# A change to a kernel

A Trainium2 kernel in Tile for eight cores. Each change is traced through the code before it is run; then its result is given, and at the end why.

## The inputs

From the reference program:

~~~python
kernel_name = 'mk_adaln_d2_jaxref_r8_0a9a56'
~~~

The reference program's inputs, by name, type and shape, before any split over the cores:

~~~text
L0_attn_x: bfloat16 [4, 512, 128]
L0_attn_Wqkv: bfloat16 [384, 128]
L0_attn_Wout: bfloat16 [128, 128]
L0_attn_bout: bfloat16 [128]
L0_ffn_rms_w: bfloat16 [128]
L0_ffn_gate_w: bfloat16 [8, 128]
L0_ffn_W1: bfloat16 [8, 128, 512]
L0_ffn_b1: bfloat16 [8, 512]
L0_ffn_W2: bfloat16 [8, 512, 128]
L0_ffn_b2: bfloat16 [8, 128]
L0_c: bfloat16 [4, 128]
L0_wmod: bfloat16 [128, 768]
L1_attn_past_states: bfloat16 [2, 1, 256, 128]
L1_attn_Wq: bfloat16 [128, 128]
L1_attn_bq: bfloat16 [128]
L1_attn_Wk: bfloat16 [128, 128]
L1_attn_bk: bfloat16 [128]
L1_attn_Wv: bfloat16 [128, 128]
L1_attn_bv: bfloat16 [128]
L1_attn_Wo: bfloat16 [128, 128]
L1_attn_bo: bfloat16 [128]
L1_attn_Wrq: bfloat16 [128, 128]
L1_attn_brq: bfloat16 [128]
L1_attn_Wrk: bfloat16 [128, 128]
L1_attn_brk: bfloat16 [128]
L1_attn_Wrv: bfloat16 [128, 128]
L1_attn_brv: bfloat16 [128]
L1_attn_Wg: bfloat16 [256, 128]
L1_attn_bg: bfloat16 [128]
L1_ffn_Wg: bfloat16 [128, 8]
L1_ffn_W1: bfloat16 [8, 128, 512]
L1_ffn_W3: bfloat16 [8, 128, 512]
L1_ffn_W2: bfloat16 [8, 512, 128]
L1_c: bfloat16 [4, 128]
L1_wmod: bfloat16 [128, 768]
~~~

## The kernel

This version passes the check below. Parts that the changes do not touch are left out, as marked.

~~~python
import contextlib
import numpy as np
import concourse.bass as bass
import concourse.tile as tile
from concourse import mybir
from concourse.libnrt import (
    PhysicalAddress,
    get_dma_mask_from_physical,
    logical_to_physical_core_id,
)
F32 = mybir.dt.float32
BF = mybir.dt.bfloat16
FH = mybir.dt.float16
ALU = mybir.AluOpType
ACTF = mybir.ActivationFunctionType
AX = mybir.AxisListType
SCALE = 8.0 ** -0.5
NEG = -1.0e30
def input_shard_spec():
    b = ("core_a", "core_b")
    return {
        "L0_attn_x": (b, None, None),
        "L0_c": (b, None),
        "L1_c": (b, None),
    }
# ... lines 26 to 29 left out
    def add(name, a):
        nonlocal off
        a = np.asarray(a, np.float32)
        cols[name] = (off, a.shape[1])
        parts.append(a)
        off += a.shape[1]
# ... lines 36 to 53 left out
def kernel(tc, ins, outs):
    nc = tc.nc
    out = outs[0]
    V, S, G, T = nc.vector, nc.scalar, nc.gpsimd, nc.tensor
    common, cols, percore = _tables()
    groups = [list(range(8))]
    NCOM = common.shape[1]
    com_d = nc.inline_tensor(common, name="com_tab")
    per_d = nc.inline_tensor(percore, name="per_tab")
    pid = nc.partition_id()
    par = pid % 2
    st = contextlib.ExitStack()
    with st:
        wp = st.enter_context(tc.sbuf_pool(name="w", bufs=1))
        sp = st.enter_context(tc.sbuf_pool(name="s", bufs=2))
# ... lines 69 to 72 left out
        def bmx():
            return pmx.tile([128, 512], F32, name="mx")
        def bex():
            return pex.tile([128, 512], F32, name="ex")
        def misc(dt=F32):
            return pm.tile([128, 512 if dt == F32 else 1024], dt, name="misc")
        x0 = ins["L0_attn_x"]
        SY = nc.sync
        def load(name, shape, ap, eng=None, dt=BF):
            t = wp.tile(shape, dt, name=name)
            (eng or SY).dma_start(out=t[:], in_=ap)
            return t
        def col(name, v, eng=None):
            return load(name, [128, 1], v.rearrange("(d o) -> d o", o=1), eng)
        xf = load("xf", [128, 4, 128], x0[0].rearrange("(t p) d -> p t d", p=128))
        com = load("com", [128, NCOM], com_d[:, :], S, F32)
# ... lines 89 to 94 left out
        gatew = load("gatew", [8, 128], ins["L0_ffn_gate_w"][:, :])
        bout_bc = load("bout_bc", [128, 128], ins["L0_attn_bout"].rearrange("(o d) -> o d", o=1).to_broadcast([128, 128]))
        rmsw = col("rmsw", ins["L0_ffn_rms_w"])
        past = load("past", [128, 4, 128], ins["L1_attn_past_states"].rearrange("q b (t p) d -> p (q b t) d", p=128))
# ... lines 99 to 108 left out
        b1p = wp.tile([128, 512], BF, name="b1p")
        b2p = wp.tile([128, 1024], BF, name="b2p")
        biasq = wp.tile([128, 2, 512], BF, name="biasq")
        mpl_s, mpl_r, mpad = [], [], []
        for blk in range(2):
            a = wp.tile([128, 4, 4, 32], FH, name=f"mpls{blk}")
            V.memset(a[:], 0.0)
            mpl_s.append(a)
            a = wp.tile([128, 4, 4, 32], FH, name=f"mplr{blk}")
            V.memset(a[:], 0.0)
            mpl_r.append(a)
            a = wp.tile([128, 128], FH, name=f"mpad{blk}")
            V.memset(a[:], 0.0)
            mpad.append(a)
        pts = [wp.tile([128, 512], FH, name=f"pt{i}") for i in range(8)]
        pt_n = [0]
        def next_pt(kind):
            pt_n[0] += 1
            return pts[pt_n[0] % 4 + 4 * kind] if kind < 2 else pts[pt_n[0] % 8]
        va0 = wp.tile([128, 4, 16, 17], FH, name="va0")
        var = wp.tile([128, 4, 16, 17], FH, name="var")
        va1 = wp.tile([128, 4, 16, 17], FH, name="va1")
# ... lines 131 to 133 left out
        mh = wp.tile([128, 8], F32, name="mh")
        G.memset(mh[:], -0.5)
        kz0 = wp.tile([128, 16, 512], FH, name="kz0")
        kzr = wp.tile([128, 16, 512], FH, name="kzr")
        for i in range(4):
            G.memset(kz0[:, 4 * i:4 * i + 4].rearrange("p a b -> p (a b)").bitcast(F32), 0.0)
        zero = wp.tile([128, 1], F32, name="zero")
        V.memset(zero[:], 0.0)
        for i, t in enumerate(pts):
            if i < 4:
                V.memset(t[:].rearrange("p (a k) -> p a k", a=2)[:, :, 0:64], 0.0)
            else:
                V.memset(t[:, 0:64], 0.0)
        w1 = load("w1", [128, 8, 512], ins["L0_ffn_W1"].rearrange("e d f -> d e f"))
        w2 = load("w2", [128, 8, 4, 128], ins["L0_ffn_W2"].rearrange("e (f c) d -> f e c d", c=4))
        SY.dma_start(out=b1p[0:8, :], in_=ins["L0_ffn_b1"][:, :])
        f1 = load("f1", [128, 8, 512], ins["L1_ffn_W1"].rearrange("e d f -> d e f"))
        def tab(name):
            o, n = cols[name]
            return com[:, o:o + n]
        hT1 = wp.tile([128, 2, 2, 128], FH, name="hT1")
        hTp = wp.tile([128, 2, 2, 128], FH, name="hTp")
        every = wp.tile([128, 8, 256], BF, name="every")
        S.activation(every[:].rearrange("p a b -> p (a b)").bitcast(F32), com[:, 0:1].to_broadcast([128, 1024]), ACTF.Copy, scale=0.0)
        cc = st.enter_context(tc.collective(replica_groups=groups, shared_outs=[hTp[:], every[:]], sems=3))
        sem_x = cc.sems[0:2]
        sem_g = cc.sems[2]
        idf = tab("ident")
        idb = wp.tile([128, 128], BF, name="idb")
        V.tensor_copy(idb[:], idf)
        sgq, sgk, aug, iota8, hm = tab("sgq"), tab("sgk"), tab("aug"), tab("iota8"), tab("hm")
        acopy = lambda o, i: S.activation(o, i, ACTF.Copy)
        idh = wp.tile([128, 128], FH, name="idh")
        acopy(idh[:], idf)
        hmb = wp.tile([128, 4, 128], FH, name="hmb")
        acopy(hmb[:], hm.unsqueeze(2).to_broadcast([128, 4, 128]))
        mkb = wp.tile([128, 64], BF, name="mkb")
        mqb = wp.tile([128, 256], BF, name="mqb")
        e0 = wp.tile([128, 128], BF, name="e0")
        def rstd(ms_ap, n, eps, nm):
            r = sp.tile([128, n], F32, name=f"r{n}{nm}")
            v = sp.tile([128, n], F32, name=f"v{n}{nm}")
            V.tensor_scalar(v[:], ms_ap, eps, None, ALU.add)
            G.tensor_tensor(r[:], v[:], mh[:, 0:n], ALU.pow)
            return r
        def stats(aps, nm):
            n = len(aps)
            bs = sp.tile([128, n, 6], F32, name=f"bs{n}{nm}")
            mv = sp.tile([128, n, 2], F32, name=f"mv{n}{nm}")
            for i, a in enumerate(aps):
                V.bn_stats(bs[:, i], a)
                V.bn_aggr(mv[:, i], bs[:, i])
            return mv
        def lnorm(dst_list, aps, nm):
            mv = stats(aps, nm)
            r = rstd(mv[:, :, 1], len(aps), 1e-5, nm)
            if nm == "a":
                G.tensor_scalar(one[:], r[:, 0:1], 0.0, 1.0, ALU.mult, ALU.add)
            for i, a in enumerate(aps):
                V.tensor_scalar(dst_list[i], a, mv[:, i, 0:1], r[:, i:i + 1], ALU.subtract, ALU.mult)
        one = wp.tile([128, 1], F32, name="one")
        zf = wp.tile([128, 4, 128], F32, name="zf")
        lnorm([zf[:, i] for i in range(4)], [xf[:, i] for i in range(4)], "a")
        gcopy = lambda o, i: G.tensor_scalar(o, i, one[:], None, ALU.mult)
        gcopy(mqb[:], per[:, 64:320])
        gcopy(mkb[:], per[:, 0:64])
        gzero = lambda o: gcopy(o, zero[:].to_broadcast([128, o.shape[1]]))
        gzero(b2p[:].bitcast(F32))
        gzero(biasq[:].rearrange("p a b -> p (a b)").bitcast(F32))
        SY.dma_start(out=b2p[0:1, :], in_=ins["L0_ffn_b2"].rearrange("(o e) d -> o (e d)", o=1))
        for i, n in enumerate(("bq", "brq")):
            for r in range(3):
                SY.dma_start(out=biasq[0:1, i].rearrange("p (h z) -> p h z", z=32)[:, :, 8 * r:8 * r + 8],
                             in_=ins["L1_attn_" + n].rearrange("(o h e) -> o h e", o=1, e=8))
        def mods(ct, wm, nm):
            sg = sp.tile([128, 1], F32, name="sg")
            S.activation(sg[:], ct[:], ACTF.Tanh, scale=0.5)
            sc = sp.tile([128, 1], F32, name="sc")
            hc = sp.tile([128, 1], F32, name="hc")
            V.tensor_scalar(hc[:], ct[:], 0.5, None, ALU.mult)
            V.scalar_tensor_tensor(sc[:], sg[:], 1.0, hc[:], ALU.add, ALU.mult)
            s3 = wp.tile([128, 3], BF, name="s3" + nm)
            rs = sp.tile([128, 1], F32, name="rs_")
# ... lines 217 to 224 left out
            mt = wp.tile([128, 6], F32, name="mt" + nm)
# ... lines 226 to 231 left out
            mr = wp.tile([128, 6 - s0, 128], F32, name="mr" + nm)
# ... lines 233 to 236 left out
            def clampg(g, n, neg=-0.25):
                a = sp.tile([128, n], F32, name=f"cga{n}")
                b = sp.tile([128, n], F32, name=f"cgb{n}")
                V.tensor_scalar(b[:], g, neg, None, ALU.min)
                V.scalar_tensor_tensor(a[:], g, 0.25, b[:], ALU.max, ALU.subtract)
                V.scalar_tensor_tensor(a[:], g, 0.0, a[:], ALU.is_ge, ALU.mult)
                V.tensor_tensor(g, a[:], b[:], ALU.add)
# ... lines 244 to 247 left out
            def finish():
                pos = wp.tile([128, 1], F32, name="pos")
                V.tensor_scalar(pos[:], hf[:, 256:257], 0.0, 1.0, ALU.mult, ALU.add)
                neg = wp.tile([128, 1], F32, name="neg")
                V.tensor_scalar(neg[:], pos[:], -0.25, None, ALU.mult)
                V.tensor_scalar(mr[:, 2], mr[:, 2], pos[:], None, ALU.add)
                clampg(mr[:, 0], 128, neg[:])
                clampg(mr[:, 3], 128, neg[:])
            return mt, mr, finish
        mt0, mr0, mods0_end = mods(c0, wmod0, "0")
        def replicate(name, src, eng):
            t = wp.tile([128, 4, 4, 32], BF, name=name)
            G.memset(t[:, :, :, 24:32], 0.0)
            for r in range(3):
                eng(t[:, :, :, 8 * r:8 * r + 8], src.rearrange("p (g j e) -> p g j e", g=4, j=4))
            return t
        def trps(src, n=128):
            ps = misc(BF)
            T.transpose(ps[:, 0:n], src, idb[0:n, 0:n])
            return ps[:, 0:n]
        wq0 = replicate("wq0", trps(wqkv[:, 0]), acopy)
        wk0 = replicate("wk0", trps(wqkv[:, 1]), acopy)
        wv0 = wp.tile([128, 128], BF, name="wv0")
        acopy(wv0[:], trps(wqkv[:, 2]))
        woutT = wp.tile([128, 128], F32, name="woutT")
        acopy(woutT[:], trps(wout[:]))
        gwT = wp.tile([128, 8], F32, name="gwT")
        acopy(gwT[:], trps(gatew[:], 8))
        gcopy(e0[:], tab("e0"))
        e2 = wp.tile([128, 128], BF, name="e2")
# ... lines 278 to 282 left out
        wo1 = wp.tile([128, 128], F32, name="wo1")
        gcopy(wo1[:], wl["Wo"][:])
        wgt = wp.tile([128, 8], F32, name="wgt")
# ... lines 286 to 288 left out
        def ksplit(dst, ps, p):
            n = ps.shape[1]
            t = sp.tile([128, 512], FH, name="kst")
            S.activation(t[:, 0:n], ps, ACTF.Identity, bias=aug[:, p:p + 1])
            V.scalar_tensor_tensor(dst, t[:, 0:n], sgk[:, p:p + 1], ps, ALU.mult, ALU.add)
        def vsplit(va, kb, n, ps):
            v = ps.rearrange("p (k h e) -> p k h e", k=n, h=16)
            for k in range(n):
                S.activation(va[:, kb + k, :, 0:8], v[:, k], ACTF.Copy)
                V.tensor_tensor(va[:, kb + k, :, 8:16], v[:, k], va[:, kb + k, :, 0:8], ALU.subtract)
        def qsplit(ps):
            t = sp.tile([128, 512], FH, name="qst")
            S.activation(t[:], ps, ACTF.Copy)
            q = sp.tile([128, 4, 128], FH, name="qs")
            V.scalar_tensor_tensor(q[:].rearrange("p g q -> p (g q)"), t[:], sgq[:, 0:1], ps, ALU.mult, ALU.add)
            return q
        def qmask(q):
            m = sp.tile([128, 4, 4, 128], FH, name="qm")
            for g in range(2):
                V.tensor_tensor(m[:, g], q[:, g].unsqueeze(1).to_broadcast([128, 4, 128]), hmb[:], ALU.mult)
            for j in range(4):
                S.activation(m[:, 2:4, j], q[:, 2:4], ACTF.Copy, scale=hm[:, j:j + 1])
            return m[:].rearrange("p g j q -> p (g j) q")
        def attn_half(st_, ks, blk):
            qs, qm = st_["q"], st_["qm"]
            mpl = mpl_s[blk]
            cq = sp.tile([128, 4, 128], FH, name="cq")
            st_["cq"] = cq
            mh2 = sp.tile([128, 2, 4, 4], F32, name="mh2")
            for hf_ in range(2):
                for un in range(8):
                    b = bmx()
                    g, j = un // 2, 2 * un % 4
                    for i in range(2):
                        T.matmul(b[:, 256 * i:256 * i + 256], qm[:, 2 * un + i], ks[:, g, 256 * hf_:256 * hf_ + 256], start=True, stop=True)
                    V.tensor_reduce(mh2[:, hf_, g, j:j + 2], b[:].rearrange("p (a t) -> p a t", a=2), AX.X, ALU.max, negate=True)
                    if hf_ and un % 4 == 3:
                        V.tensor_tensor(mpl[:, g - 1:g + 1, :, 24], mh2[:, 0, g - 1:g + 1], mh2[:, 1, g - 1:g + 1], ALU.min)
                        max_rows(mpl, g, cq, qs)
                    yield
        def max_rows(mpl, g, cq, qs):
            mps = misc()
            for i, k in enumerate((g - 1, g)):
                T.matmul(mps[:, i * 128:(i + 1) * 128], mpl[:, k].rearrange("p j z -> p (j z)"), idh[:], start=True, stop=True)
            V.tensor_tensor(cq[:, g - 1:g + 1], mps[:, 0:256].rearrange("p (g q) -> p g q", q=128), qs[:, g - 1:g + 1], ALU.add)
        def attn_max(st_, qa, ka, P, causal, blk):
            qs = st_["q"]
            mpl = (mpl_s if P == 1 else mpl_r)[blk]
            cq = sp.tile([128, 4, 128], FH, name="cq")
            st_["cq"] = cq
            small = causal and blk == 0
            for un in range(8 if small else 16):
                b = bmx()
                if small:
                    for i in range(2):
                        h = 2 * un + i
                        T.matmul(b[:, 256 * i:256 * i + 256], idb[:], mqb[:], start=True, stop=False)
                        T.matmul(b[:, 256 * i:256 * i + 256], qa(h), ka(h)[:, 0:256], start=False, stop=True)
                    h0, n = 2 * un, 2
                else:
                    h0, n = un, 1
                    if causal:
                        T.matmul(b[:, 256:512], idb[:], mqb[:], start=True, stop=False)
                        T.matmul(b[:, 256:512], qa(h0), ka(h0)[:, 256:512], start=False, stop=True)
                        T.matmul(b[:, 0:256], qa(h0), ka(h0)[:, 0:256], start=True, stop=True)
                    else:
                        T.matmul(b[:], qa(h0), ka(h0), start=True, stop=True)
                g, j = h0 // 4, h0 % 4
                if P == 2:
                    V.tensor_reduce(mpl[:, g, j, 24:26], b[:].rearrange("p (q t) -> p q t", q=2), AX.X, ALU.max, negate=True)
                else:
                    V.tensor_reduce(mpl[:, g, j:j + n, 24], b[:].rearrange("p (a t) -> p a t", a=n), AX.X, ALU.max, negate=True)
                if (h0 + n) % 8 == 0:
                    max_rows(mpl, g, cq, qs)
                yield
        def attn_exp(key, st_, kz, va, P, causal, blk):
            cq = st_["cq"]
            t1 = sp.tile([128, 2, 2, 16, 8], F32, name="t1")[:, 0:P]
            small = causal and blk == 0
            kind = (0 if small else 1) if causal else 2
            for p in range(P):
                ot = po.tile([128, 512], F32, name="o")
                o = ot[:, 0:272].rearrange("p (h e) -> p h e", h=16)
                pend = []
                for un in range(8 if small or P == 2 else 16):
                    if small:
                        pcs = [(256 * i + 128 * s, 2 * un + i, 1 - s, 64 * (1 - s)) for i in range(2) for s in range(2)]
                    elif causal:
                        pcs = [(128 * s, un, 3 - s, 64 * (s == 0)) for s in range(4)]
                    elif P == 2:
                        pcs = [(256 * i + 128 * s, 2 * un + i, 2 * p + s, 0) for i in range(2) for s in range(2)]
                    else:
                        pcs = [(128 * s, un, s, 0) for s in range(4)]
                    b = bex()
                    for c_, h, kb, q0 in pcs:
                        diag = causal and kb >= (0 if small else 2)
                        T.matmul(b[:, c_ + q0:c_ + 128], kz[:, h, kb * 128:(kb + 1) * 128], cq[:, h // 4, q0:128], start=True, stop=not diag)
                        if diag:
                            T.matmul(b[:, c_ + q0:c_ + q0 + 64], idb[:], mkb[:], start=False, stop=True)
                    pt = next_pt(kind)
                    if small:
                        v = lambda t: t[:].rearrange("p (a k) -> p a k", a=2)[:, :, 64:256]
                    elif causal:
                        v = lambda t: t[:, 64:512]
                    else:
                        v = lambda t: t[:]
                    S.activation(v(pt), v(b), ACTF.Exp, scale=SCALE)
                    def pv(pcs=pcs, pt=pt):
                        hs_ = [x[1] for x in pcs]
                        for k, (c_, h, kb, q0) in enumerate(pcs):
                            T.matmul(o[:, h], pt[:, c_:c_ + 128], va[:, kb, h], start=(k == 0 or hs_[k - 1] != h),
                                     stop=(k == len(pcs) - 1 or hs_[k + 1] != h))
                    pend.append(pv)
                    if len(pend) > 2:
                        pend.pop(0)()
                    yield
                for f_ in pend:
                    f_()
                rc = sp.tile([128, 16], F32, name="rc")
                V.reciprocal(rc[:], o[:, :, 16])
                V.tensor_tensor(t1[:, p].rearrange("p l h e -> p h l e"), o[:, :, 0:16].rearrange("p h (l e) -> p h l e", l=2),
                                rc[:].unsqueeze(2).unsqueeze(3).to_broadcast([128, 16, 2, 8]), ALU.mult)
                yield
            ps = misc()
            n = 2 * P
            tv = t1.rearrange("p a l h e -> p (a l) (h e)")
            for k in range(n):
                T.matmul(ps[:, 0:128], tv[:, k], idf, start=(k == 0), stop=(k == n - 1))
            st_["c"] = ps[:, 0:128]
            yield
        tp = misc()
        for i in range(4):
            T.transpose(tp[:, i * 128:(i + 1) * 128], zf[:, i], idf)
        hf = wp.tile([128, 512], F32, name="hf")
        hTs = wp.tile([128, 2, 512], FH, name="hTs")
        for c_ in (slice(0, 256), slice(256, 512)):
            S.activation(hTs[:, 0, c_], tp[:, c_], ACTF.Identity, scale=mt0[:, 1:2], bias=mt0[:, 0:1])
            V.tensor_scalar(hf[:, c_], tp[:, c_], mt0[:, 1:2], mt0[:, 0:1], ALU.mult, ALU.add)
            V.tensor_tensor(hTs[:, 1, c_], hf[:, c_], hTs[:, 0, c_], ALU.subtract)
        hq = wp.tile([128, 2, 2, 128], FH, name="hq")
        for l in range(2):
            V.tensor_copy(hq[:, l], hTs[:, l].rearrange("p (b a c) -> p c b a", c=2, b=2)[:, bass.ds(par, 1)].rearrange("p c b a -> p (c b) a"))
        def spread(kz, ks, g0, ng, c0_, n):
            kv = kz[:].rearrange("p (g j) k -> p j g k", j=4)
            for j in range(4):
                r_ = slice(32 * j, 32 * j + 32)
                SY.dma_start(out=kv[r_, j, g0:g0 + ng, c0_:c0_ + n], in_=ks[r_, g0:g0 + ng, c0_:c0_ + n])
        def keys(ks, kz, w, parts, aug_half, bank):
            for g in range(4):
# ... lines 438 to 440 left out
                if aug_half:
                    for p in range(2):
                        ksplit(ks[:, g, 256 * p:256 * p + 256], b[:, 256 * p:256 * p + 256], p)
                else:
                    ksplit(ks[:, g], b[:], 0)
                if g % 2:
                    spread(kz, ks, g - 1, 2, 0, 512)
                yield
        def values(va, kb, w, parts):
            ps = misc()
            for i, pl in enumerate(parts):
                for k, a in enumerate(pl):
                    T.matmul(ps[:, i * 128:(i + 1) * 128], a, w, start=(k == 0), stop=(k == len(pl) - 1))
            vsplit(va, kb, len(parts), ps[:, 0:128 * len(parts)])
        ks0 = wp.tile([128, 4, 512], FH, name="ks0")
        kz1 = kz0
        xb = wp.tile([128, 2, 128], F32, name="xb")
        gab = wp.tile([128, 128], F32, name="gab")
        rmsf = wp.tile([128, 1], F32, name="rmsf")
        def l0_consts():
            mods0_end()
            V.tensor_tensor(woutT[:], woutT[:], mr0[:, 0], ALU.mult)
            V.tensor_tensor(gab[:], mr0[:, 0], bout_bc[:], ALU.mult)
            for blk in range(2):
                V.tensor_tensor(xb[:, blk], xo[:, blk], gab[:], ALU.add)
            V.tensor_copy(rmsf[:], rmsw[:])
        ksr = wp.tile([128, 4, 512], FH, name="ksr")
        prep = {}
        def prep_gen():
            prep["m1"] = mods(c1, wmod1, "1")
            yield
            tp = misc(BF)
            for i in range(4):
                T.transpose(tp[:, i * 128:(i + 1) * 128], past[:, i], idb[:])
            pT = wp.tile([128, 512], BF, name="pT")
# ... lines 476 to 479 left out
            bf = wp.tile([128, 4], F32, name="bf")
            for i, n in enumerate(("bv", "bo", "brv", "bg")):
                V.tensor_copy(bf[:, i:i + 1], bl[n][:])
            bop = wp.tile([128, 1], F32, name="bop")
# ... lines 484 to 486 left out
            bgh = wp.tile([128, 1], F32, name="bgh")
# ... lines 488 to 490 left out
        x1 = wp.tile([128, 2, 128], F32, name="x1")
        x2 = wp.tile([128, 2, 128], F32, name="x2")
        x3 = wp.tile([128, 2, 128], F32, name="x3")
        def bc_mask(m8, pool):
            r = []
            for i in range(2):
                bv = pool()[:].rearrange("p (e q) -> p e q", e=4)
                for e in range(4):
                    T.matmul(bv[:, e], m8[:, 4 * i + e:4 * i + e + 1].to_broadcast([128, 128]), idh[:], start=True, stop=True)
                r.append(bv)
            return r
        def top8(lps):
            lg = lps
            v8 = sp.tile([128, 8], F32, name="v8")
            i8 = sp.tile([128, 8], mybir.dt.uint32, name="i8")
            V.max(v8[:], lg)
            V.max_index(i8[:], v8[:], lg)
            i8f = sp.tile([128, 8], F32, name="i8f")
            V.tensor_copy(i8f[:], i8[:])
            return lg, v8, i8f
        def exchange(blk):
            for arm in tc.SwitchCoreId([mybir.EngineType.Pool], n=512):
                lg = arm.logical
                peer = lg - lg % 8 + ((lg % 8) ^ 1)
                pd = logical_to_physical_core_id(peer, arm.node_id_4, trn_type="TRN2")
                ps_ = logical_to_physical_core_id(lg, arm.node_id_4, trn_type="TRN2")
                pa = PhysicalAddress.from_phys(pd)
                mask = get_dma_mask_from_physical(ps_, pd)
                cc.remote_dma(hTp[:, blk], hT1[:, blk], remote_sem=sem_x[blk], pid=pa.pnc, routing_id=pa.rid, dma_engine_mask=mask)
        def l0_query(st_, blk):
            ps = misc()
            for g in range(4):
                for l in range(2):
                    T.matmul(ps[:, g * 128:(g + 1) * 128], wq0[:, g].rearrange("p j z -> p (j z)"), hq[:, l, blk], start=(l == 0), stop=(l == 1))
            st_["q"] = qsplit(ps[:])
            st_["qm"] = qmask(st_["q"])
        def l0_tail(st_, blk):
            ct = sp.tile([128, 128], F32, name="ct")
# ... lines 529 to 534 left out
            z = sp.tile([128, 128], F32, name="z")
# ... lines 536 to 540 left out
            ms = sp.tile([128, 1], F32, name="ms")
            zq = sp.tile([128, 128], F32, name="zq")
# ... lines 543 to 545 left out
            zh = sp.tile([128, 128], F32, name="zh")
# ... lines 547 to 550 left out
            xn = sp.tile([128, 128], F32, name="xn")
            S.activation(xn[:], tp[:, 0:128], ACTF.Copy, scale=rmsf[:])
            xs = sp.tile([128, 2, 128], FH, name="xs")
# ... lines 554 to 561 left out
            nm = sp.tile([128, 1], F32, name="nm")
            V.tensor_scalar(nm[:], v8[:, 0:1], -1.0, None, ALU.mult)
            ex = sp.tile([128, 8], F32, name="ex")
            se = sp.tile([128, 1], F32, name="se")
            S.activation(ex[:], lg, ACTF.Exp, bias=nm[:], accum_out=se[:])
            rs = sp.tile([128, 1], F32, name="rs")
# ... lines 568 to 570 left out
            mw = sp.tile([128, 8], F32, name="mw")
# ... lines 572 to 576 left out
            mbs = sp.tile([128, 8, 128], FH, name="mbs")
            xm = sp.tile([128, 2, 8, 128], FH, name="xm")
# ... lines 579 to 584 left out
            mT = sp.tile([128, 128], FH, name="mT")
            acopy(mT[:], ps[:, 0:128])
            hp = misc()
            hs = sp.tile([128, 2, 4, 128], FH, name="hs")
            hsv = hs[:].rearrange("p l c q -> p l (c q)")
            th = sp.tile([128, 512], F32, name="th")
            hsf = sp.tile([128, 512], F32, name="hsf")
            def w1_part(fc):
                for e in range(8):
                    for l in range(2):
                        T.matmul(hp[:, fc * 128:(fc + 1) * 128], w1[:, e].rearrange("p (f c) -> p c f", c=4)[:, fc], xm[:, l, e], start=(e == 0 and l == 0), stop=False)
                    if e == 3:
                        yield
                T.matmul(hp[:, fc * 128:(fc + 1) * 128], b1p[:].rearrange("p (f c) -> p c f", c=4)[:, fc], mT[:], start=False, stop=True)
                yield
            def silu_half(k):
                c_ = slice(256 * k, 256 * k + 256)
                S.activation(th[:, c_], hp[:, c_], ACTF.Tanh, scale=0.5)
                V.scalar_tensor_tensor(hsf[:, c_], th[:, c_], 1.0, hp[:, c_], ALU.add, ALU.mult)
                acopy(hsv[:, 0, c_], hsf[:, c_])
                V.tensor_tensor(hsv[:, 1, c_], hsf[:, c_], hsv[:, 0, c_], ALU.subtract)
# ... lines 606 to 613 left out
            for k in range(2):
                for g in range(2):
                    if k == 0:
                        T.matmul(b[g][:], e2[:], b2p[:, 512 * g:512 * g + 512], start=True, stop=False)
                    for l in range(2):
                        for fc in (2 * k, 2 * k + 1):
                            T.matmul(b[g][:].rearrange("p (e d) -> p e d", e=4), hs[:, l, fc], w2[:, 4 * g:4 * g + 4, fc], start=False, stop=(k == 1 and l == 1 and fc == 3))
                        yield
            bv = lambda e: b[e // 4][:, (e % 4) * 128:(e % 4 + 1) * 128]
            acc = [sp.tile([128, 128], F32, name=f"acc{i}") for i in range(2)]
            for e in range(4):
                if e < 2:
                    V.tensor_scalar(acc[e][:], bv(e), mw[:, e:e + 1], None, ALU.mult)
                else:
                    V.scalar_tensor_tensor(acc[e % 2][:], bv(e), mw[:, e:e + 1], acc[e % 2][:], ALU.mult, ALU.add)
            yield
            ys = sp.tile([128, 2, 128], F32, name="ys")
            for e in range(2):
                S.activation(ys[:, e], bv(6 + e), ACTF.Copy, scale=mw[:, 6 + e:7 + e])
            for e in range(4, 6):
                V.scalar_tensor_tensor(acc[e % 2][:], bv(e), mw[:, e:e + 1], acc[e % 2][:], ALU.mult, ALU.add)
# ... lines 635 to 637 left out
            t = sp.tile([128, 128], F32, name="t0")
# ... lines 639 to 641 left out
            z1 = sp.tile([128, 128], F32, name="z")
# ... lines 643 to 647 left out
            h1 = sp.tile([128, 128], F32, name="h1")
            mt1 = prep["m1"][0]
            S.activation(hT1[:, blk, 0], tp[:, 0:128], ACTF.Identity, scale=mt1[:, 1:2], bias=mt1[:, 0:1])
            V.tensor_scalar(h1[:], tp[:, 0:128], mt1[:, 1:2], mt1[:, 0:1], ALU.mult, ALU.add)
            V.tensor_tensor(hT1[:, blk, 1], h1[:], hT1[:, blk, 0], ALU.subtract)
            exchange(blk)
            yield
        def adv(g, n=1000):
            for _ in range(n):
                try:
                    next(g)
                except StopIteration:
                    return
        def merge(*jobs):
            tot = max(n for _, n in jobs)
            done = [0] * len(jobs)
            for t in range(1, tot + 1):
                for i, (g, n) in enumerate(jobs):
                    while done[i] * tot < n * t:
                        adv(g, 1)
                        done[i] += 1
        A = [{}, {}]
        f3, f2 = w1, w2
        ks1 = ks0
        def key_part(part, src):
            c_ = slice(128 * part, 128 * part + 128)
            b = bmx()
            for g in range(4):
                for l in range(2):
                    T.matmul(b[:, g * 128:(g + 1) * 128], wk1[:, g].rearrange("p j z -> p (j z)"), src[:, l], start=(l == 0), stop=(l == 1))
            t = sp.tile([128, 512], FH, name="kst")
            S.activation(t[:], b[:], ACTF.Identity, bias=aug[:, 0:1])
            V.scalar_tensor_tensor(ks1[:, :, c_], t[:].rearrange("p (g k) -> p g k", g=4), sgk[:, 0:1], b[:].rearrange("p (g k) -> p g k", g=4), ALU.mult, ALU.add)
            yield
        def val_part(part, src):
            values(va1, part, wl["Wv"][:], [[src[:, l] for l in range(2)]])
        yo = wp.tile([128, 2, 128], BF, name="yo")
        def qproj(w, parts, bi):
            ps = misc()
            for g in range(4):
                for k, a in enumerate(parts):
                    T.matmul(ps[:, g * 128:(g + 1) * 128], w[:, g].rearrange("p j z -> p (j z)"), a, start=(k == 0), stop=False)
                T.matmul(ps[:, g * 128:(g + 1) * 128], biasq[:, bi, g * 128:(g + 1) * 128], e0[:], start=False, stop=True)
            return qsplit(ps[:])
        def l1_mid(st_, blk):
            bop = prep["bop"]
            ct = sp.tile([128, 128], F32, name="ct")
            acopy(ct[:], st_["c"])
            yield
            ps = misc()
            T.matmul(ps[:, 0:128], wo1[:], ct[:], start=True, stop=True)
            yield
            oT = sp.tile([128, 128], F32, name="oT")
            V.tensor_scalar(oT[:], ps[:, 0:128], bop[:], None, ALU.add)
            os_ = sp.tile([128, 2, 128], FH, name="os")
            V.tensor_copy(os_[:, 0], oT[:])
            V.tensor_tensor(os_[:, 1], oT[:], os_[:, 0], ALU.subtract)
            st_["q"] = qproj(wrq1, [os_[:, 0], os_[:, 1]], 1)
            st_["oT"], st_["os"] = oT, os_
            yield
        def l1_mix(st_, blk):
            oT, os_ = st_["oT"], st_["os"]
            mt1, bgh, brv = prep["m1"][0], prep["bgh"], prep["brv"]
            rT = sp.tile([128, 128], F32, name="rT")
            V.tensor_scalar(rT[:], st_["c"], 0.5, brv, ALU.mult, ALU.add)
            rTh = sp.tile([128, 128], FH, name="rTh")
            V.tensor_copy(rTh[:], rT[:])
            yield
            ps = misc()
            for l in range(2):
                T.matmul(ps[:, 0:128], wg2[:, 0], os_[:, l], start=(l == 0), stop=False)
            T.matmul(ps[:, 0:128], wg2[:, 1], rTh[:], start=False, stop=True)
            tg = sp.tile([128, 128], F32, name="tg")
            S.activation(tg[:], ps[:, 0:128], ACTF.Tanh, scale=0.5, bias=bgh[:])
            yield
            df = sp.tile([128, 128], F32, name="df")
# ... lines 724 to 726 left out
            mx = sp.tile([128, 128], F32, name="mx")
# ... lines 728 to 731 left out
            yield
            V.tensor_tensor(x3[:, blk], x2[:, blk], tp[:, 0:128], ALU.add)
            z = sp.tile([128, 128], F32, name="z")
            lnorm([z[:]], [x3[:, blk]], "e")
            yield
            tp = misc()
            T.transpose(tp[:, 0:128], z[:], idf)
            yield
            xf3 = sp.tile([128, 128], F32, name="xn")
            V.tensor_scalar(xf3[:], tp[:, 0:128], mt1[:, 4:5], mt1[:, 3:4], ALU.mult, ALU.add)
            xn = sp.tile([128, 128], FH, name="xn3")
            acopy(xn[:], xf3[:])
            yield
            ps = misc()
            T.matmul(ps[:, 0:8], xf3[:], wgt[:], start=True, stop=True)
            lg, v8, i8f = top8(ps[:, 0:8])
            yield
            dd = sp.tile([128, 1], F32, name="dd")
            V.tensor_tensor(dd[:], v8[:, 0:1], v8[:, 1:2], ALU.subtract)
            th = sp.tile([128, 1], F32, name="th1")
            S.activation(th[:], dd[:], ACTF.Tanh, scale=0.5)
            wa = sp.tile([128, 1], F32, name="wa")
            V.tensor_scalar(wa[:], th[:], 0.5, 0.5, ALU.mult, ALU.add)
            wb = sp.tile([128, 1], F32, name="wb")
            V.tensor_scalar(wb[:], th[:], -0.5, 0.5, ALU.mult, ALU.add)
            ma = sp.tile([128, 8], F32, name="ma")
            V.tensor_scalar(ma[:], iota8, i8f[:, 0:1], wa[:], ALU.is_equal, ALU.mult)
            mb_ = sp.tile([128, 8], F32, name="mb_")
            V.tensor_scalar(mb_[:], iota8, i8f[:, 1:2], wb[:], ALU.is_equal, ALU.mult)
            m8 = sp.tile([128, 8], FH, name="m8")
            V.tensor_tensor(m8[:], ma[:], mb_[:], ALU.add)
            yield
            mb = bc_mask(m8[:], bmx)
            xm = sp.tile([128, 2, 8, 128], FH, name="xm")[:, 0]
            for i in range(2):
                V.tensor_tensor(xm[:, 4 * i:4 * i + 4], mb[i], xn[:].unsqueeze(1).to_broadcast([128, 4, 128]), ALU.mult)
            st_["xn"], st_["xm"] = xn, xm
            yield
        def l1_ffn(st_, blk):
            xn, xm = st_["xn"], st_["xm"]
            yt = po.tile([128, 512], F32, name="o")
            y = yt[:, 0:128]
            for e in range(8):
                b1, b3 = bex(), bmx()
                for fc in range(4):
                    T.matmul(b1[:, fc * 128:(fc + 1) * 128], f1[:, e].rearrange("p (f c) -> p c f", c=4)[:, fc], xn[:], start=True, stop=True)
                yield
                for fc in range(4):
                    T.matmul(b3[:, fc * 128:(fc + 1) * 128], f3[:, e].rearrange("p (f c) -> p c f", c=4)[:, fc], xm[:, e], start=True, stop=True)
                sl = sp.tile([128, 512], F32, name="th")
                S.activation(sl[:], b1[:], ACTF.Silu)
                g = sp.tile([128, 4, 128], FH, name="g")
                V.tensor_tensor(g[:].rearrange("p c q -> p (c q)"), b3[:], sl[:], ALU.mult)
                yield
                for fc in range(4):
                    T.matmul(y, g[:, fc], f2[:, e, fc], start=(e == 0 and fc == 0), stop=(e == 7 and fc == 3))
                yield
            t = sp.tile([128, 128], F32, name="t0")
            V.tensor_tensor(t[:], y, prep["m1"][1][:, 0], ALU.mult)
            V.tensor_tensor(yo[:, blk], t[:], x3[:, blk], ALU.add)
            yield
        B = [{}, {}]
        def l1_query(blk):
            B[blk]["q"] = qproj(wq1, [hT1[:, blk, l] for l in range(2)], 0)
            B[blk]["qm"] = qmask(B[blk]["q"])
        def l1_keys(blk):
            yield from key_part(2 * blk, hT1[:, blk])
            if not blk:
                l1_query(blk)
                yield
            cc.wait_inc(sem_x[blk], 16, acquire=[hTp[:, blk]])
            yield from key_part(2 * blk + 1, hTp[:, blk])
            spread(kz1, ks1, 0, 4, 256 * blk, 256)
        def l1_late():
            yield
            l1_query(1)
            for blk in range(2):
                yield
                val_part(2 * blk, hT1[:, blk])
                yield
                val_part(2 * blk + 1, hTp[:, blk])
        def l1_back(blk):
            yield from attn_exp("", B[blk], kz1, va1, 1, False, blk)
            yield from l1_mid(B[blk], blk)
        def l1_rec(blk):
            yield from attn_exp("", B[blk], kzr, var, 2, False, blk)
            yield from l1_mix(B[blk], blk)
        def l0_vals():
            values(va0, 0, wv0[:], [[hTs[:, l, kb * 128:(kb + 1) * 128] for l in range(2)] for kb in range(4)])
            yield
        def l0_back(blk):
            yield from attn_exp("", A[blk], kz0, va0, 1, True, blk)
            yield from l0_tail(A[blk], blk)
        k0 = keys(ks0, kz0, wk0, [hTs[:, 0], hTs[:, 1]], False, bex)
        m0, m1 = [attn_max(A[i], lambda h, i=i: A[i]["qm"][:, h], lambda h: ks0[:, h // 4], 1, True, i) for i in range(2)]
        l0_query(A[0], 0)
        adv(k0, 1)
        adv(m0, 1)
        adv(k0, 1)
        adv(m0, 2)
        adv(k0, 1)
        adv(m0, 2)
        adv(k0, 1)
        l0_query(A[1], 1)
        adv(m0, 2)
        adv(l0_vals())
        l0_consts()
        adv(m0)
        b0, b1 = l0_back(0), l0_back(1)
        merge((m1, 8), (b0, 8))
        pg = prep_gen()
        merge((m1, 8), (b0, 6), (b1, 6))
        merge((b1, 12), (b0, 8), (pg, 2))
        merge((b1, 12), (b0, 16), (pg, 6))
        adv(pg)
        merge((b1, 10), (b0, 6))
        adv(b0)
        q0 = l1_keys(0)
        merge((b1, 5), (q0, 3))
        adv(q0)
        m0 = attn_half(B[0], ks1, 0)
        merge((b1, 8), (m0, 8))
        adv(b1)
        SY.dma_start(out=f3[:], in_=ins["L1_ffn_W3"].rearrange("e d f -> d e f"))
        SY.dma_start(out=f2[:], in_=ins["L1_ffn_W2"].rearrange("e (f c) d -> f e c d", c=4))
        adv(l1_keys(1))
        m1 = attn_max(B[1], lambda h: B[1]["qm"][:, h], lambda h: ks1[:, h // 4], 1, False, 1)
        recm = lambda i: attn_max(B[i], lambda h: B[i]["q"][:, h // 4], lambda h: kzr[:, h], 2, False, i)
        e0_, e1_ = l1_back(0), l1_back(1)
        merge((m0, 8), (l1_late(), 6))
        merge((m1, 8), (e0_, 9))
        merge((m1, 4), (e0_, 6))
        adv(e0_)
        merge((m1, 4), (e1_, 5))
        adv(m1)
        m0 = recm(0)
        merge((m0, 8), (e1_, 12))
        r0, r1 = l1_rec(0), l1_rec(1)
        merge((m0, 4), (e1_, 6))
        adv(e1_)
        merge((m0, 4), (r0, 4))
        adv(m0)
        m1 = recm(1)
        merge((m1, 8), (r0, 9))
        merge((m1, 8), (r0, 8), (r1, 4))
        adv(m1)
        merge((r1, 15), (r0, 10))
        adv(r0)
        f0, f1_ = l1_ffn(B[0], 0), l1_ffn(B[1], 1)
        merge((f0, 22), (r1, 11))
        adv(r1), adv(f0)
        adv(f1_)
        outv = out.rearrange("b (k a c) d -> b a c k d", c=2, k=2)
        nc.sync.dma_start(out=outv[0][:, 0], in_=yo[:])
        for arm in tc.SwitchCoreId([mybir.EngineType.Pool], n=512):
            lg = arm.logical
            rk = lg % 8
            if rk != 0:
                pd = logical_to_physical_core_id(lg - rk, arm.node_id_4, trn_type="TRN2")
                ps_ = logical_to_physical_core_id(lg, arm.node_id_4, trn_type="TRN2")
                pa = PhysicalAddress.from_phys(pd)
                mask = get_dma_mask_from_physical(ps_, pd)
                cc.remote_dma(every[:, rk], yo[:].rearrange("p k d -> p (k d)"), remote_sem=sem_g, pid=pa.pnc, routing_id=pa.rid, dma_engine_mask=mask)
            else:
                cc.wait_inc(sem_g, 16 * 3 + 8 * 4, acquire=[every[:]])
        ev = every[:].rearrange("p (b c) (k d) -> p b c k d", c=2, k=2)
        nc.sync.dma_start(out=outv[0][:, 1], in_=ev[:, 0, 1])
        for i in range(2, 8):
            b, k = i // 2, i % 2
            (nc.sync if k else S).dma_start(out=out.rearrange("b (k a c) d -> b k a c d", c=2, k=2)[b, k], in_=ev[:, b, :, k])
~~~

## The check

Each version is built for the chip and then run in the instruction-level simulator with its race detector on. The run must end, and the outputs must be finite and agree with the reference within bounds. A version can fail by a data race, a semaphore race, a deadlock, NaN or inf, wrong values, a read of memory that it has not written, or a refusal by the build. The simulator fills memory that was never written with NaN and refuses most reads of bytes that still belong to an earlier tile. Tile gives a tile its slot at its first write; tiles of one tag take their slots in the order in which the code first writes them, while other ready work may be reordered; a deadlock over slots is found when the kernel is built.

## Change 1, to the kernel above

~~~diff
--- before.py
+++ after.py
@@ -153,11 +153,11 @@
             return com[:, o:o + n]
         hT1 = wp.tile([128, 2, 2, 128], FH, name="hT1")
         hTp = wp.tile([128, 2, 2, 128], FH, name="hTp")
-        every = wp.tile([128, 8, 256], BF, name="every")
-        S.activation(every[:].rearrange("p a b -> p (a b)").bitcast(F32), com[:, 0:1].to_broadcast([128, 1024]), ACTF.Copy, scale=0.0)
-        cc = st.enter_context(tc.collective(replica_groups=groups, shared_outs=[hTp[:], every[:]], sems=3))
+        every = wp.tile([128, 2, 8, 128], BF, name="every")
+        S.activation(every[:].rearrange("p k r d -> p (k r d)").bitcast(F32), com[:, 0:1].to_broadcast([128, 1024]), ACTF.Copy, scale=0.0)
+        cc = st.enter_context(tc.collective(replica_groups=groups, shared_outs=[hTp[:], every[:]], sems=4))
         sem_x = cc.sems[0:2]
-        sem_g = cc.sems[2]
+        sem_g = cc.sems[2:4]
         idf = tab("ident")
         idb = wp.tile([128, 128], BF, name="idb")
         V.tensor_copy(idb[:], idf)
@@ -369,6 +369,7 @@
             for p in range(P):
                 ot = po.tile([128, 512], F32, name="o")
                 o = ot[:, 0:272].rearrange("p (h e) -> p h e", h=16)
+                oc = lambda h, kb: h if P == 1 else 8 * (kb // 2) + h % 8
                 pend = []
                 for un in range(8 if small or P == 2 else 16):
                     if small:
@@ -376,7 +377,7 @@
                     elif causal:
                         pcs = [(128 * s, un, 3 - s, 64 * (s == 0)) for s in range(4)]
                     elif P == 2:
-                        pcs = [(256 * i + 128 * s, 2 * un + i, 2 * p + s, 0) for i in range(2) for s in range(2)]
+                        pcs = [(256 * i + 128 * s, 8 * p + 2 * (un // 2) + i, 2 * (un % 2) + s, 0) for i in range(2) for s in range(2)]
                     else:
                         pcs = [(128 * s, un, s, 0) for s in range(4)]
                     b = bex()
@@ -396,7 +397,7 @@
                     def pv(pcs=pcs, pt=pt):
                         hs_ = [x[1] for x in pcs]
                         for k, (c_, h, kb, q0) in enumerate(pcs):
-                            T.matmul(o[:, h], pt[:, c_:c_ + 128], va[:, kb, h], start=(k == 0 or hs_[k - 1] != h),
+                            T.matmul(o[:, oc(h, kb)], pt[:, c_:c_ + 128], va[:, kb, h], start=(k == 0 or hs_[k - 1] != h),
                                      stop=(k == len(pcs) - 1 or hs_[k + 1] != h))
                     pend.append(pv)
                     if len(pend) > 2:
@@ -406,8 +407,14 @@
                     f_()
                 rc = sp.tile([128, 16], F32, name="rc")
                 V.reciprocal(rc[:], o[:, :, 16])
-                V.tensor_tensor(t1[:, p].rearrange("p l h e -> p h l e"), o[:, :, 0:16].rearrange("p h (l e) -> p h l e", l=2),
-                                rc[:].unsqueeze(2).unsqueeze(3).to_broadcast([128, 16, 2, 8]), ALU.mult)
+                if P == 1:
+                    V.tensor_tensor(t1[:, p].rearrange("p l h e -> p h l e"), o[:, :, 0:16].rearrange("p h (l e) -> p h l e", l=2),
+                                    rc[:].unsqueeze(2).unsqueeze(3).to_broadcast([128, 16, 2, 8]), ALU.mult)
+                else:
+                    for i in range(2):
+                        V.tensor_tensor(t1[:, i, :, 8 * p:8 * p + 8].rearrange("p l h e -> p h l e"),
+                                        o[:, 8 * i:8 * i + 8, 0:16].rearrange("p h (l e) -> p h l e", l=2),
+                                        rc[:, 8 * i:8 * i + 8].unsqueeze(2).unsqueeze(3).to_broadcast([128, 8, 2, 8]), ALU.mult)
                 yield
             ps = misc()
             n = 2 * P
@@ -681,7 +688,6 @@
             yield
         def val_part(part, src):
             values(va1, part, wl["Wv"][:], [[src[:, l] for l in range(2)]])
-        yo = wp.tile([128, 2, 128], BF, name="yo")
         def qproj(w, parts, bi):
             ps = misc()
             for g in range(4):
@@ -741,6 +747,7 @@
             V.tensor_scalar(xf3[:], tp[:, 0:128], mt1[:, 4:5], mt1[:, 3:4], ALU.mult, ALU.add)
             xn = sp.tile([128, 128], FH, name="xn3")
             acopy(xn[:], xf3[:])
+            st_["xn"] = xn
             yield
             ps = misc()
             T.matmul(ps[:, 0:8], xf3[:], wgt[:], start=True, stop=True)
@@ -765,31 +772,58 @@
             xm = sp.tile([128, 2, 8, 128], FH, name="xm")[:, 0]
             for i in range(2):
                 V.tensor_tensor(xm[:, 4 * i:4 * i + 4], mb[i], xn[:].unsqueeze(1).to_broadcast([128, 4, 128]), ALU.mult)
-            st_["xn"], st_["xm"] = xn, xm
-            yield
-        def l1_ffn(st_, blk):
-            xn, xm = st_["xn"], st_["xm"]
+            st_["xm"] = xm
+            yield
+        def l1_ffn_a(st_, blk):
+            xn = st_["xn"]
+            st_["sl"] = []
+            for e in range(8):
+                b1 = bex()
+                for fc in range(4):
+                    T.matmul(b1[:, fc * 128:(fc + 1) * 128], f1[:, e].rearrange("p (f c) -> p c f", c=4)[:, fc], xn[:], start=True, stop=True)
+                sl = kz1[:, 8 * blk + e]
+                S.activation(sl, b1[:], ACTF.Silu)
+                st_["sl"].append(sl)
+                yield
+        def l1_ffn_b(st_, blk):
+            xm = st_["xm"]
             yt = po.tile([128, 512], F32, name="o")
             y = yt[:, 0:128]
+            pend = []
             for e in range(8):
-                b1, b3 = bex(), bmx()
-                for fc in range(4):
-                    T.matmul(b1[:, fc * 128:(fc + 1) * 128], f1[:, e].rearrange("p (f c) -> p c f", c=4)[:, fc], xn[:], start=True, stop=True)
-                yield
+                b3 = bmx()
                 for fc in range(4):
                     T.matmul(b3[:, fc * 128:(fc + 1) * 128], f3[:, e].rearrange("p (f c) -> p c f", c=4)[:, fc], xm[:, e], start=True, stop=True)
-                sl = sp.tile([128, 512], F32, name="th")
-                S.activation(sl[:], b1[:], ACTF.Silu)
-                g = sp.tile([128, 4, 128], FH, name="g")
-                V.tensor_tensor(g[:].rearrange("p c q -> p (c q)"), b3[:], sl[:], ALU.mult)
+                g = ks1[:, e % 4].rearrange("p (c q) -> p c q", c=4)
+                V.tensor_tensor(ks1[:, e % 4], b3[:], st_["sl"][e], ALU.mult)
+                def last(e=e, g=g):
+                    for fc in range(4):
+                        T.matmul(y, g[:, fc], f2[:, e, fc], start=(e == 0 and fc == 0), stop=(e == 7 and fc == 3))
+                pend.append(last)
+                if e > 1:
+                    pend.pop(0)()
                 yield
-                for fc in range(4):
-                    T.matmul(y, g[:, fc], f2[:, e, fc], start=(e == 0 and fc == 0), stop=(e == 7 and fc == 3))
-                yield
+            for f_ in pend:
+                f_()
             t = sp.tile([128, 128], F32, name="t0")
             V.tensor_tensor(t[:], y, prep["m1"][1][:, 0], ALU.mult)
-            V.tensor_tensor(yo[:, blk], t[:], x3[:, blk], ALU.add)
-            yield
+            V.tensor_tensor(every[:, blk, 0], t[:], x3[:, blk], ALU.add)
+            yield
+        def gather(blk):
+            for arm in tc.SwitchCoreId([mybir.EngineType.Pool], n=512):
+                lg = arm.logical
+                rk = lg % 8
+                if rk != 0:
+                    pd = logical_to_physical_core_id(lg - rk, arm.node_id_4, trn_type="TRN2")
+                    ps_ = logical_to_physical_core_id(lg, arm.node_id_4, trn_type="TRN2")
+                    pa = PhysicalAddress.from_phys(pd)
+                    mask = get_dma_mask_from_physical(ps_, pd)
+                    cc.remote_dma(every[:, blk, rk], every[:, blk, 0], remote_sem=sem_g[blk], pid=pa.pnc, routing_id=pa.rid, dma_engine_mask=mask)
+        def finish(blk):
+            for arm in tc.SwitchCoreId([mybir.EngineType.Pool], n=512):
+                if arm.logical % 8 == 0:
+                    cc.wait_inc(sem_g[blk], 16 * 3 + 8 * 4, acquire=[every[:, blk]])
+            SY.dma_start(out=out.rearrange("b (k a c) d -> k a b (c d)", c=2, k=2)[blk], in_=every[:, blk].rearrange("p (b c) d -> p b (c d)", c=2))
         B = [{}, {}]
         def l1_query(blk):
             B[blk]["q"] = qproj(wq1, [hT1[:, blk, l] for l in range(2)], 0)
@@ -858,44 +892,33 @@
         m1 = attn_max(B[1], lambda h: B[1]["qm"][:, h], lambda h: ks1[:, h // 4], 1, False, 1)
         recm = lambda i: attn_max(B[i], lambda h: B[i]["q"][:, h // 4], lambda h: kzr[:, h], 2, False, i)
         e0_, e1_ = l1_back(0), l1_back(1)
-        merge((m0, 8), (l1_late(), 6))
-        merge((m1, 8), (e0_, 9))
-        merge((m1, 4), (e0_, 6))
+        lt = l1_late()
+        merge((m0, 4), (lt, 7))
+        merge((m0, 4), (e0_, 3))
+        adv(m0)
+        merge((m1, 12), (e0_, 15))
+        merge((m1, 4), (e0_, 3), (e1_, 2))
         adv(e0_)
-        merge((m1, 4), (e1_, 5))
-        adv(m1)
         m0 = recm(0)
-        merge((m0, 8), (e1_, 12))
+        merge((m0, 14), (e1_, 16))
         r0, r1 = l1_rec(0), l1_rec(1)
-        merge((m0, 4), (e1_, 6))
+        merge((m0, 2), (e1_, 3), (r0, 1))
         adv(e1_)
-        merge((m0, 4), (r0, 4))
-        adv(m0)
         m1 = recm(1)
-        merge((m1, 8), (r0, 9))
-        merge((m1, 8), (r0, 8), (r1, 4))
-        adv(m1)
-        merge((r1, 15), (r0, 10))
+        merge((m1, 14), (r0, 16))
+        merge((m1, 2), (r0, 1), (r1, 3))
+        merge((r1, 16), (r0, 12))
         adv(r0)
-        f0, f1_ = l1_ffn(B[0], 0), l1_ffn(B[1], 1)
-        merge((f0, 22), (r1, 11))
-        adv(r1), adv(f0)
-        adv(f1_)
-        outv = out.rearrange("b (k a c) d -> b a c k d", c=2, k=2)
-        nc.sync.dma_start(out=outv[0][:, 0], in_=yo[:])
-        for arm in tc.SwitchCoreId([mybir.EngineType.Pool], n=512):
-            lg = arm.logical
-            rk = lg % 8
-            if rk != 0:
-                pd = logical_to_physical_core_id(lg - rk, arm.node_id_4, trn_type="TRN2")
-                ps_ = logical_to_physical_core_id(lg, arm.node_id_4, trn_type="TRN2")
-                pa = PhysicalAddress.from_phys(pd)
-                mask = get_dma_mask_from_physical(ps_, pd)
-                cc.remote_dma(every[:, rk], yo[:].rearrange("p k d -> p (k d)"), remote_sem=sem_g, pid=pa.pnc, routing_id=pa.rid, dma_engine_mask=mask)
-            else:
-                cc.wait_inc(sem_g, 16 * 3 + 8 * 4, acquire=[every[:]])
-        ev = every[:].rearrange("p (b c) (k d) -> p b c k d", c=2, k=2)
-        nc.sync.dma_start(out=outv[0][:, 1], in_=ev[:, 0, 1])
-        for i in range(2, 8):
-            b, k = i // 2, i % 2
-            (nc.sync if k else S).dma_start(out=out.rearrange("b (k a c) d -> b k a c d", c=2, k=2)[b, k], in_=ev[:, b, :, k])
+        fa, fb = l1_ffn_a(B[0], 0), l1_ffn_b(B[0], 0)
+        merge((r1, 2), (fa, 4))
+        merge((r1, 5), (fa, 4), (fb, 6))
+        adv(fb)
+        gather(0)
+        fa, fb = l1_ffn_a(B[1], 1), l1_ffn_b(B[1], 1)
+        adv(r1, 1)
+        merge((r1, 3), (fa, 7))
+        adv(r1), adv(fa)
+        finish(0)
+        adv(fb)
+        gather(1)
+        finish(1)
~~~

### Trace

1. The hunks in order.
 - `every` becomes [128, 2, 8, 128] BF, still 4096 bytes per partition; semaphores go from 3 to 4; `sem_g` becomes a pair.
 - `oc` maps P=2 outputs to 8·half + h%8.
 - `pcs` for P=2 gives pass p heads 8p to 8p+7 over all four key blocks.
 - The `pv` target uses `oc`.
 - The t1 writes for P=2 split by half.
 - `yo` (512 bytes) goes.
 - `st_["xn"]` is set three yields earlier.
 - `l1_ffn` splits in two, with `sl` in `kz1`, `g` in `ks1` and the result in `every[:, blk, 0]`.
 - `gather` and `finish` are new, per block.
 - The merge schedule is rewritten.

2. P=2 attention. At p=0, un=0 gives heads 0,1 with kb 0,1; un=1 gives heads 0,1 with kb 2,3; un=7 gives heads 6,7 with kb 2,3. At p=1, un=7 gives heads 14,15. Each `pcs` lists (head, kb), (head, kb+1), next head, so `start` falls on k=0 and 2 and `stop` on k=1 and 3. `oc(14, 2)` = 8+6 = 14, and `oc(h, 0)` = h%8. So 16 distinct columns of `o` are filled per pass. Does `start` damage neighbours? The Trainium skill's PSUM page says it clears bits over the bank, not data. Each two-matmul group closes before the next begins in that bank, so finished sums stay.

3. Normalisation. `rc` covers o[:, 0:16, 16]. Half i reads `o[:, 8 * i:8 * i + 8, 0:16]` and writes `t1[:, i, :, 8 * p:8 * p + 8]`; shapes on both sides are [128, 8, 2, 8]. Over p=0,1 and i=0,1 all of t1 is written before the four summing matmuls, which view it as (a l)(h e) with a = half, as earlier. No element is unwritten or swapped.

4. Is `cq` written, in code order, before it is read?
 - `attn_half` m0 has had 8 nexts. With four more, the 12th is hf_=1, un=3, whose `max_rows` writes groups 0 and 1. Then e0_ takes 3 nexts, heads 0 to 2, group 0. `adv(m0)` confirms groups 2 and 3, written at the 16th.
 - `lt`: five yields, so 7 advances exhaust it. `va1` and B[1]'s q and qm exist before m1 or any `pv`.
 - m1 takes 12+4 = 16 nexts and is complete. e1_ gets two nexts (heads 0, 1) in that last merge; group 0 came at un=7.
 - recm(0) takes 14+2; r0's first next needs group 0 only.
 - recm(1) takes 14+2; r1's first three nexts use heads 0 to 3.

 Every read follows its writer.

5. Does e0_ install q before recm(0)? An e generator has 16+1+1 nexts of attention and 3 of `l1_mid`, 21 in all. e0_ takes 3+15+3 = 21 and e1_ takes 2+16+3 = 21. `st_["q"]` is set inside the last, and recm's `qs = st_["q"]` runs at its first next, later.

6. Slots of `cq`, `qs` and `o`. `cq`: recm(0)'s tile takes B[0]'s old slot after e0_ ends; recm(1)'s takes B[1]'s after `adv(e1_)`. `qs`: l1_mid(0) takes B[0]'s query slot, last read by m0; l1_mid(1) takes B[1]'s, last read at m1's 16th next. `o`: e1_ first writes `o` at its third next, after e0_'s reads at its 17th; r1's third next comes after r0's 18th. No later tile is needed in order to release an earlier one, so no slot cycle is visible.

7. Yields of `l1_mix` (partly left out). `xn` is set at visible next 6, plus any hidden yields. r1 has 3+16 = 19 attention nexts, then 2+5+1 = 8 of the mix; the merge with fa gives a ninth before fa's first next reads `st_["xn"]`. Up to three hidden yields fit. The old budget for r1 (4+15+11 = 30 before `adv(r1)`) fits a small number. For r0, `adv(r0)` settles it. `xm` for block 1 is set before `adv(fb)` by `adv(r1)`.

8. FFN buffers. `sl = kz1[:, 8 * blk + e]` overwrites key rows whose last readers are e0_ and e1_, both exhausted; `kzr` serves r0 and r1. `ks1` was last read by m1 and by `spread`; the shared tile makes Tile order those reads before the new writes. fb trip t uses sl[t-1] while fa has at least 4+1 at t=1 and 8 at t=6, so the list index exists. g slot e%4: e=4 reuses slot 0, whose `last(0)` was issued at e=2. `pend` pops e=0 to 5 inside and 6, 7 after; `start` at the first and `stop` at the last. `y` sits alone in a 512-float bank. The Vector operands are one PSUM and one SBUF input with an FP16 SBUF output, legal; FP16 silu keeps 11 bits, finer than the BF16 output.

9. Gather. On rank r the source `every[:, blk, 0]` is written by Vector and its destination on rank 0 is slot r, 1 to 7. Does any remote write meet rank 0's slot 0? `if rk != 0` excludes it. Can block 1 arrivals meet finish(0)'s read? The block is now the outer axis: bytes 0 to 2047 against 2048 to 4095, disjoint. The zeroing still precedes `tc.collective`. Nonzero ranks read zeros and their own slot, never NaN.

10. Semaphores. The old total 16·3+8·4 covers seven senders' masks; each new transfer uses the same mask per sender over 128 partitions, so each `sem_g[blk]` reaches 80. Each is waited on once, so block 1's increments cannot satisfy block 0's wait. Rank 0's Pool blocks in finish(0), but senders' gather(0) needs nothing from rank 0 after the L1 exchange, whose send precedes. Fb has no Pool work. No cycle arises.

11. Output. The destination view [blk] is [128, 4, 256], with c stride 128 and d stride 1 merging; the source is [128, (b c), d] to [128, 4, 256]. Rank 2b+c lands at row 256k+2a+c, which matches `hq`'s split by `par`. Dtypes stay BF, so no cast is needed on sync.

12. Weighing. The riskiest new access is rank 0's output read of `every[:, blk]`, closed by `cc.wait_inc(sem_g[blk], 16 * 3 + 8 * 4, acquire=[every[:, blk]])`. What remains open is how the builder takes the empty switch arms and local writes into a shared output; the printed lines show no conflict. The forecast is that it passes.

Verdict before the run: it passes the check (chance of passing: 82 in 100).

### Result

The version passed the check.

## Why change 1 passed

A near version read memory that it had not written, or went out of bounds:

~~~text
concourse.bass_interp.WorkerFailure: Worker process crashed during simulation: 5 (exit code 1), 6 (exit code 1)
Worker 5 raised RuntimeError: Attempt to read data for sbuf tensor va1_198 (id: 52) accessed memory that's partially uninitialized
(The other workers' errors are in this exception's `raised`, and on stderr.)
~~~

From that version to this one:

~~~diff
--- before.py
+++ after.py
@@ -894,6 +894,6 @@
         e0_, e1_ = l1_back(0), l1_back(1)
         lt = l1_late()
-        merge((m0, 4), (lt, 4))
-        merge((m0, 4), (e0_, 3), (lt, 2))
+        merge((m0, 4), (lt, 7))
+        merge((m0, 4), (e0_, 3))
         adv(m0)
         merge((m1, 12), (e0_, 15))
~~~

The place most easily broken is `va1` under the new schedule. `attn_exp` holds back `pv` calls and issues the first when `len(pend) > 2`, that is in e0_'s third next. It reads `va[:, kb, h]` for head 0, kb 0 to 3.

`l1_late` has five yields, and its last `val_part`, which writes kb 3 of block 1, runs in the sixth next. `merge((m0, 4), (lt, 7))` exhausts it before `merge((m0, 4), (e0_, 3))` begins. The unchanged kernel was protected by `merge((m0, 8), (l1_late(), 6))`, also ahead of e0_.

The near version gave `lt` four nexts, then two beside e0_. In that second merge `lt`'s fifth next falls at t=1 and its sixth at t=3, but jobs advance in order, so e0_'s third next at t=3 comes first. Its matmul names kb 3 before `val_part` writes it. That is the message: `va1_198` "partially uninitialized". Each matmul reads a single kb, so the written kb 0 to 2 do not explain "partially"; `vsplit` fills only columns 0 to 15 of the 17, and a column 16 set in lines not printed would account for it. The message does not name the matmul, but in the printed code only `vsplit`, behind its own write, and the `pv` calls of `attn_exp` read `va1`, and this `pv` call is the only one issued ahead of its writer.

The rule is from the code and the message: a read issued before the first writer of its bytes sees unwritten memory. Nothing was run on a chip.

The trace in hindsight. Step 4 decided it: "five yields, so 7 advances exhaust it" and "`va1` ... exist before m1 or any `pv`" are right; the sixth next does the last write.

Step 10 is false in "Rank 0's Pool blocks in finish(0)": `cc.wait_inc` by default executes nothing and holds no engine; it is the later output read of `every[:, blk]` that waits for 80.

Step 7 allows for left-out lines in `l1_mix`; step 6 assumes a count of `po` buffers that is not printed. The pass settles step 12's doubts about the empty switch arms and the local writes into a shared output, as far as build and simulator go.

To carry over. When a schedule of interleaved generators is redrawn, count each producer's nexts, including the one after its last yield, and place each write before the consumer's first read of it, deferred reads included, minding the job order within one merge step.
